# Retiming of the side jobs (projections, transposes, gate, rank, output copies) within the attention-and-routing step schedule

A Trainium2 kernel in raw Bass, reviewed for correctness before it was run.

## The reference

~~~python
import numpy as np
import jax
import jax.numpy as jnp
def _softmax(x, axis=-1):
    return jax.nn.softmax(x, axis=axis)
def _gelu(x):
    return jax.nn.gelu(x, approximate=True)
def _silu(x):
    return jax.nn.silu(x)
def _sigmoid(x):
    return jax.nn.sigmoid(x)
def _layernorm(x, axis=-1, eps=1e-05):
    m = jnp.mean(x, axis=axis, keepdims=True)
    v = jnp.var(x, axis=axis, keepdims=True)
    return (x - m) / jnp.sqrt(v + eps)
def _scatter_add(tgt, idx, src, axis=0):
    return tgt.at[idx].add(src)
def _segment_sum(src, seg, n):
    return jax.ops.segment_sum(src, seg, n)
kernel_name = 'mk_lm_tower_d1_tok_ids1024_r4_e93758'
def setup_inputs(seed: int=0):
    np.random.seed(seed)
    _w = jnp.asarray
    def _rec_inputs():
        import jax
        import jax.numpy as jnp
        _rk = jax.random.key(seed)
        x = jax.random.randint(jax.random.fold_in(_rk, 1), (16, 1024), 0, 12564, jnp.int32)
        return x
    x = _rec_inputs()
    def _L0_tok_setup():
        import jax, jax.numpy as jnp
        import numpy as np
        VOCAB = 50257
        NUM_DIM = 256
        BATCH = 4
        SEQ = 1024
        key = jax.random.key(seed)
        k_tok, k_w, k_b = jax.random.split(key, 3)
        tokens = jax.random.randint(k_tok, (BATCH, SEQ), 0, VOCAB)
        weight = jax.random.normal(k_w, (NUM_DIM, VOCAB), dtype=jnp.float32) * 0.02
        bias = jax.random.normal(k_b, (NUM_DIM,), dtype=jnp.float32) * 0.02
        return {'tokens': tokens, 'weight': weight, 'bias': bias}
    _L0_tok_all = _L0_tok_setup()
    _L0_tok_in = {k: v for k, v in _L0_tok_all.items() if k in ('weight', 'bias')}
    del _L0_tok_all
    def _L0_attn_setup():
        import jax, jax.numpy as jnp
        import numpy as np
        EMBED_DIM = 256
        NUM_HEADS = 16
        HEAD_DIM = EMBED_DIM // NUM_HEADS
        SCALE = HEAD_DIM ** (-0.5)
        key = jax.random.key(seed)
        ks = jax.random.split(key, 5)
        B, N, C = (2, 512, EMBED_DIM)
        x = jax.random.normal(ks[0], (B, N, C), dtype=jnp.float32)
        w_qkv = jax.random.normal(ks[1], (3 * C, C), dtype=jnp.float32) * C ** (-0.5)
        b_qkv = jax.random.normal(ks[2], (3 * C,), dtype=jnp.float32) * 0.01
        w_out = jax.random.normal(ks[3], (C, C), dtype=jnp.float32) * C ** (-0.5)
        b_out = jax.random.normal(ks[4], (C,), dtype=jnp.float32) * 0.01
        return {'x': x, 'w_qkv': w_qkv, 'b_qkv': b_qkv, 'w_out': w_out, 'b_out': b_out}
    _L0_attn_all = _L0_attn_setup()
    _L0_attn_in = {k: v for k, v in _L0_attn_all.items() if k in ('w_qkv', 'b_qkv', 'w_out', 'b_out')}
    del _L0_attn_all
    def _L0_ffn_setup():
        import jax, jax.numpy as jnp
        import numpy as np
        D_MODEL = 256
        D_FF = 512
        NUM_EXPERTS = 16
        TOP_K = 2
        CAPACITY_FACTOR = 1.25
        BATCH, SEQ = (4, 512)
        key = jax.random.key(seed)
        k0, k1, k2, k3 = jax.random.split(key, 4)
        x = jax.random.normal(k0, (BATCH, SEQ, D_MODEL), jnp.float32)
        gate_w = jax.random.normal(k1, (NUM_EXPERTS, D_MODEL), jnp.float32) / np.float32(np.sqrt(D_MODEL))
        w1 = jax.random.normal(k2, (NUM_EXPERTS, D_MODEL, D_FF), jnp.float32) / np.float32(np.sqrt(D_MODEL))
        w2 = jax.random.normal(k3, (NUM_EXPERTS, D_FF, D_MODEL), jnp.float32) / np.float32(np.sqrt(D_FF))
        return {'x': x, 'gate_w': gate_w, 'w1': w1, 'w2': w2}
    _L0_ffn_all = _L0_ffn_setup()
    _L0_ffn_in = {k: v for k, v in _L0_ffn_all.items() if k in ('gate_w', 'w1', 'w2')}
    del _L0_ffn_all
    return {'x': x, 'L0_tok_weight': _L0_tok_in['weight'], 'L0_tok_bias': _L0_tok_in['bias'], 'L0_attn_w_qkv': _L0_attn_in['w_qkv'], 'L0_attn_b_qkv': _L0_attn_in['b_qkv'], 'L0_attn_w_out': _L0_attn_in['w_out'], 'L0_attn_b_out': _L0_attn_in['b_out'], 'L0_ffn_gate_w': _L0_ffn_in['gate_w'], 'L0_ffn_w1': _L0_ffn_in['w1'], 'L0_ffn_w2': _L0_ffn_in['w2']}
def reference(x, L0_tok_weight, L0_tok_bias, L0_attn_w_qkv, L0_attn_b_qkv, L0_attn_w_out, L0_attn_b_out, L0_ffn_gate_w, L0_ffn_w1, L0_ffn_w2):
    import jax
    import jax.numpy as jnp
    def _L0_tok_ref(tokens, weight, bias):
        import jax, jax.numpy as jnp
        import numpy as np
        VOCAB = 50257
        NUM_DIM = 256
        BATCH = 4
        SEQ = 1024
        table = weight.T
        return jnp.take(table, tokens, axis=0) + bias
    def _L0_attn_ref(x, w_qkv, b_qkv, w_out, b_out):
        import jax, jax.numpy as jnp
        import numpy as np
        EMBED_DIM = 256
        NUM_HEADS = 16
        HEAD_DIM = EMBED_DIM // NUM_HEADS
        SCALE = HEAD_DIM ** (-0.5)
        B, N, C = x.shape
        H, D = (NUM_HEADS, HEAD_DIM)
        qkv = x @ w_qkv.T + b_qkv
        qkv = qkv.reshape(B, N, 3, H, D)
        q = qkv[:, :, 0].transpose(0, 2, 1, 3)
        k = qkv[:, :, 1].transpose(0, 2, 1, 3)
        v = qkv[:, :, 2].transpose(0, 2, 1, 3)
        scores = jnp.einsum('bhnd,bhmd->bhnm', q, k) * SCALE
        attn = jax.nn.softmax(scores, axis=-1)
        out = jnp.einsum('bhnm,bhmd->bhnd', attn, v)
        out = out.transpose(0, 2, 1, 3).reshape(B, N, C)
        return out @ w_out.T + b_out
    def _L0_ffn_ref(x, gate_w, w1, w2):
        import jax, jax.numpy as jnp
        import numpy as np
        D_MODEL = 256
        D_FF = 512
        NUM_EXPERTS = 16
        TOP_K = 2
        CAPACITY_FACTOR = 1.25
        BATCH, SEQ = (4, 512)
        B, S, d = x.shape
        T = B * S
        E, K = (NUM_EXPERTS, TOP_K)
        capacity = int(CAPACITY_FACTOR * T * K / E)
        xf = x.reshape(T, d)
        logits = xf @ gate_w.T
        probs = jax.nn.sigmoid(logits)
        top_vals, sel = jax.lax.top_k(probs, K)
        weights = top_vals / (top_vals.sum(-1, keepdims=True) + 1e-06)
        flat_sel = sel.reshape(-1)
        onehot = jax.nn.one_hot(flat_sel, E, dtype=jnp.int32)
        ranks = jnp.take_along_axis(jnp.cumsum(onehot, axis=0), flat_sel[:, None], axis=1)[:, 0] - 1
        valid = ranks < capacity
        sentinel = E * capacity
        slot = jnp.where(valid, flat_sel * capacity + ranks, sentinel)
        x_rep = jnp.repeat(xf, K, axis=0)
        padded = jnp.zeros((sentinel + 1, d), xf.dtype).at[slot].set(x_rep)
        padded = padded[:sentinel].reshape(E, capacity, d)
        h = jax.nn.gelu(jnp.einsum('ecd,edf->ecf', padded, w1), approximate=False)
        out_padded = jnp.einsum('ecf,efd->ecd', h, w2).reshape(sentinel, d)
        gathered = out_padded[jnp.minimum(slot, sentinel - 1)]
        gathered = jnp.where(valid[:, None], gathered, jnp.zeros((), xf.dtype))
        out = (gathered * weights.reshape(-1)[:, None]).reshape(T, K, d).sum(axis=1)
        return out.reshape(B, S, d)
    h = _L0_tok_ref(x, L0_tok_weight, L0_tok_bias)
    h = h + _L0_attn_ref(_layernorm(h, axis=-1), L0_attn_w_qkv, L0_attn_b_qkv, L0_attn_w_out, L0_attn_b_out)
    h = h + _L0_ffn_ref(_layernorm(h, axis=-1), L0_ffn_gate_w, L0_ffn_w1, L0_ffn_w2)
    return h
_drawn_inputs = setup_inputs
def setup_inputs(seed=0):
    import zlib
    import numpy as np
    out = dict(_drawn_inputs(seed))
    spreads = {}
    factors = {'L0_attn_b_qkv': 3.524, 'L0_attn_b_out': 4.326}
    for name, (base, spread) in spreads.items():
        noise = np.random.default_rng([zlib.crc32(name.encode()), seed]).standard_normal(out[name].shape)
        drawn = base * np.exp(spread * noise) if base else spread * noise
        out[name] = jnp.asarray(drawn.astype(out[name].dtype))
    for name, factor in factors.items():
        out[name] = (out[name] * factor).astype(out[name].dtype)
    return out
~~~

## The kernel before

This version passed the check below.

Parts that the change does not touch are left out, as marked.

~~~python
from contextlib import ExitStack
import concourse.bass as bass
from concourse import mybir
P = 128
F32 = mybir.dt.float32
BF16 = mybir.dt.bfloat16
I32 = mybir.dt.int32
U32 = mybir.dt.uint32
ALU = mybir.AluOpType
ACT = mybir.ActivationFunctionType
AX = mybir.AxisListType
EPS = 1e-5
HEADS = 16
HD = 16
G = 4
HG = HEADS // G
C = 256
CC = C // P
N = 1024
NT = N // P
E_ = 16
F = 512
FC = F // P
STEPS = 2 * NT * 2
WIN = G * STEPS
LEAD = 40
KQ = 6 * HD
KS = KQ + 3
Q_TERMS = (0, 0, 0, 1, 1, 2)
K_TERMS = (0, 1, 2, 0, 1, 0)
SC = 2 * STEPS
RING = tuple(i % 3 for i in range(SC - 1)) + (1,)
BT_AT = (13, 15, 17, 19)
OP_AT = (22, 27, 29, 33)
XT_AT = (54, 56, 59, 61)
X2T_AT = (77, 79, 81, 83)
GATE_AT, RANK_AT = 86, 109
def small_work(t):
    if t < 0:
        return None
    g, o = t // STEPS, t % STEPS
    if o == 5:
        return "o_turn", g - 1, 1
    if o in (7, 9):
        return "qk", g + 2, (o - 7) // 2
    if o == 11:
        return "v", g + 2, 0
    if o == 20:
        return "o_turn", g, 0
    if o == 25:
        return "max_turn", g + 1, 0
    for name, at, rel in (("on_turn", BT_AT, -1), ("out", OP_AT, -1), ("x_turn", XT_AT, 1), ("x2_turn", X2T_AT, -1)):
        if t in at:
            return name, 4 * rel, at.index(t)
    if t == GATE_AT:
        return "gate", -4, 0
    if t == RANK_AT:
        return "rank", -4, 0
    return None
def bank_user_before(i):
    return max(k for k in range(i - SC, i) if RING[k % SC] == RING[i])
def is_int(x):
    return isinstance(x, int)
def wait(eng, sem, value, begun=None):
    if not is_int(value) or value > 0:
        if begun is not None and not is_int(value):
            value = eng.to_reg(value)
            eng.wait_ge(begun, 1)
        eng.wait_ge(sem, value)
def attention_and_routing(nc, begun, slot_of, weight_of, dram, NB, CAP):
    SLOTS = E_ * CAP
    ctx = ExitStack()
    with ctx:
        def sb(name, shape, dt=F32):
            return ctx.enter_context(nc.sbuf_tensor(name, shape, dt))
        def sem(name):
            return ctx.enter_context(nc.semaphore(name))
        ident = sb("ident", [P, P])
        ident_bf = sb("ident_bf", [P, P], BF16)
        before_bf = sb("before_bf", [P, P], BF16)
        ones_bf = sb("ones_bf", [P, P], BF16)
        expert_iota = sb("expert_iota", [P, E_])
        minus_half = sb("minus_half", [P, NT])
# ... lines 84 to 140 left out
        s2_ps = ctx.enter_context(nc.psum_tensor("s2_ps", [P, 3, 512], F32))
        s1_ps = ctx.enter_context(nc.psum_tensor("s1_ps", [P, 3, 512], F32))
        o_ps = ctx.enter_context(nc.psum_tensor("o_ps", [P, 512], F32))
        m_ps = ctx.enter_context(nc.psum_tensor("m_ps", [P, 512], F32))
# ... lines 145 to 201 left out
        CONSTS = 10 + 2 * G
        def taken(work, w):
            name, lu, part = work
            u, b = w * G + lu, w + lu // G
            return {
                "o_turn": (on_s, u * 2 + part + 1), "qk": (qk_out, u * 2 + part + 1), "v": (v_s, u + 1),
                "max_turn": (max_rows_s, u + 1), "on_turn": (onT_s, b * 4 + part + 1), "out": (h2_s, b * 4 + part + 1),
                "x_turn": (xT_s, b * 4 + part + 1), "x2_turn": (x2T_s, b * 4 + part + 1), "gate": (gate_s, b + 1),
                "rank": (picked_s, b * 2 + 2),
            }[name]
        def windows(eng, window):
            full = (True, True, True)
            flags = lambda w: (w >= 1, 0 <= w < NB, w + 1 < NB)
            window(-1, flags(-1))
            window(0, flags(0))
            if NB > 2:
                with eng.Fori(1, NB - 1) as w:
                    window(w, full)
            window(NB - 1, flags(NB - 1))
            window(NB, flags(NB))
        def here(flags, lu):
            return flags[lu // G + 1]
        with nc.Block() as block:
            @block.sync
            def _(sp):
                for dst, src in ((wqk, dram["wqk"]), (wv, dram["wv"]), (wo, dram["wo"]), (gw, dram["gw"]), (b_qk, dram["b_qk"])):
                    sp.dma_start(dst.ap(), src).then_inc(loads, 16)
                for dst, src in ((b_tok, dram["b_tok"]), (b_v, dram["b_v"]), (b_o, dram["b_o"])):
                    sp.dma_start(dst[:, :], src.rearrange("(a n) -> a n", a=1).broadcast_to((P, C))).then_inc(loads, 16)
                def window(w, flags):
                    prv, cur, nxt = flags
                    for t in range(WIN):
                        g, o = t // STEPS, t % STEPS
                        if t == 0 and nxt:
                            wait(sp, emb_in, (w + 1) * 16 * NT, begun)
                            sp.dma_start(tok[:, :], dram["tok"][w + 1]).then_inc(tok_in, 16)
                        if is_int(w) and w == 0 and o == 1:
                            if g == 0:
                                sp.wait_ge(consts, CONSTS)
                            rows = SLOTS // G
                            sp.dma_start(
                                dram["slots"][g * rows:(g + 1) * rows, :].rearrange("(p r) c -> p r c", p=P),
                                zeros[:, 0:C].unsqueeze(1).broadcast_to((P, rows // P, C)),
                            ).then_inc(zeroed, 16)
                        if o == 14 and here(flags, g + 2):
                            u, gb, b = w * G + g + 2, (g + 2) % G, w + (g + 2) // G
                            wait(sp, split_s, u * 2 + 2, begun)
                            wait(sp, s2_s, (u - G + 1) * SC, begun)
                            for n in range(6):
                                sp.dma_start(q_stack[gb][n * HD:(n + 1) * HD, :], qk_part[Q_TERMS[n]][0:64, :]).then_inc(stack_in[gb], 16)
                                sp.dma_start(k_stack[gb][n * HD:(n + 1) * HD, :], qk_part[K_TERMS[n]][64:128, :]).then_inc(stack_in[gb], 16)
                        if o == 26 and here(flags, g + 1):
                            wait(sp, max_rows_s, w * G + g + 2, begun)
                            sp.dma_start(q_stack[(g + 1) % G][KQ:KS, :], max_rows[:, :]).then_inc(max_in[(g + 1) % G], 16)
                        if t == OP_AT[-1] + 2 and prv:
                            wait(sp, h2_s, w * 4, begun)
                            sp.dma_start(dram["h2"][w - 1], h2[:, :, :]).then_inc(h2_st, 16)
                windows(sp, window)
                wait(sp, h2_st, 16 * NB, begun)
            @block.gpsimd
            def _(pool):
                pool.memset(begun_mark[:, :], 0.0).then_inc(begun, 1)
                pool.memset(ident[:, :], 0.0).then_inc(consts, 1)
                pool.memset(ident_bf[:, :], 0.0).then_inc(consts, 1)
                pool.memset(ones_bf[:, :], 1.0).then_inc(consts, 1)
                pool.memset(minus_half[:, :], -0.5).then_inc(consts, 1)
                pool.memset(zeros[:, :], 0.0).then_inc(consts, 1)
                pool.memset(carry_bf[:, :], 0.0).then_inc(consts, 1)
                pool.iota(expert_iota[:, :], pattern=[[1, E_]], base=0, channel_multiplier=0,
                          allow_small_or_imprecise_dtypes=True).then_inc(consts, 1)
                pool.wait_ge(consts, 7)
                for m in (ident, ident_bf):
                    pool.affine_select(out=m[:, :], in_=m[:, :], compare_op=ALU.not_equal, fill=1.0, base=0,
                                       pattern=[[-1, P]], channel_multiplier=1).then_inc(consts, 1)
                pool.affine_select(out=before_bf[:, :], in_=ones_bf[:, :], compare_op=ALU.is_gt, fill=0.0, base=0,
                                   pattern=[[1, P]], channel_multiplier=-1).then_inc(consts, 1)
                for g in range(G):
                    pool.memset(v_sb[g][:, :, :, HD:32], 0.0).then_inc(v_init, 1)
                pool.wait_ge(v_init, G)
                for g in range(G):
                    pool.memset(v_sb[g][:, :, :, HD:HD + 1], 1.0).then_inc(consts, 1)
                pool.wait_ge(consts, 10 + G)
                for g in range(G):
                    pool.memset(k_stack[g][KQ:KS, :], 1.0).then_inc(consts, 1)
                pool.wait_ge(consts, CONSTS)
                pool.wait_ge(loads, 16 * 8)
                def layer_norm(src, mv, var, rstd, dst, stat_done, var_done, rstd_done, out_done, b):
                    wait(pool, stat_done, b * (2 * NT) + 2 * NT, begun)
                    pool.tensor_scalar(var, mv[:, :, 1], EPS, None, ALU.add).then_inc(var_done, 1)
                    wait(pool, var_done, b + 1, begun)
                    pool.tensor_tensor(rstd[:, :], var, minus_half[:, :], ALU.pow).then_inc(rstd_done, 1)
                    wait(pool, rstd_done, b + 1, begun)
                    for n in range(NT):
                        pool.tensor_scalar(dst[:, n, :], src[:, n, :], mv[:, n, 0:1], rstd[:, n:n + 1],
                                           ALU.subtract, ALU.mult).then_inc(out_done, 1)
                def window(w, flags):
                    prv, cur, nxt = flags
                    for t in range(WIN):
                        g, o = t // STEPS, t % STEPS
                        if o in (8, 10) and here(flags, g + 2):
                            half, u = (o - 8) // 2, w * G + g + 2
                            cols = slice(512 * half, 512 * half + 512)
                            wait(pool, qk_fulls, u * 2 + half + 1, begun)
                            wait(pool, qk_out, u * 2 + half + 1, begun)
                            pool.tensor_tensor(qk_rest[:, cols], qk_full[:, cols], qk_part[0][:, cols], ALU.subtract).then_inc(split_a, 1)
                            pool.tensor_tensor(qk_part[1][:, cols], qk_full[:, cols], qk_part[0][:, cols], ALU.subtract).then_inc(split_b, 1)
                            wait(pool, split_a, u * 2 + half + 1, begun)
                            wait(pool, split_b, u * 2 + half + 1, begun)
                            pool.tensor_tensor(qk_part[2][:, cols], qk_rest[:, cols], qk_part[1][:, cols], ALU.subtract).then_inc(split_s, 1)
                        if t == OP_AT[-1] + 3:
                            if cur:
                                wait(pool, h2_s, w * 4, begun)
                                pool.tensor_tensor(resid[:, :, :], emb[:, :, :], b_o[:, :].unsqueeze(1).broadcast_to((P, NT, C)),
                                                   ALU.add).then_inc(resid_s, 1)
                            if nxt:
                                wait(pool, tok_in, (w + 1) * 16 + 16, begun)
                                wait(pool, resid_s, w + 1, begun)
                                wait(pool, xn_s, (w + 1) * NT, begun)
                                for n in range(NT):
                                    pool.indirect_dma_start(emb[:, n, :], None, dram["table"],
                                                            bass.IndirectOffsetOnAxis(ap=tok[:, n:n + 1], axis=0)).then_inc(emb_in, 16)
                        if t == 43 and nxt:
                            wait(pool, emb_in, (w + 2) * 16 * NT, begun)
                            pool.tensor_tensor(emb[:, :, :], emb[:, :, :], b_tok[:, :].unsqueeze(1).broadcast_to((P, NT, C)),
                                               ALU.add).then_inc(emb_b, 1)
                        if t == 48 and nxt:
                            wait(pool, x_turn, (w + 1) * 4, begun)
                            layer_norm(emb, mv1, var1_sb[:, :], rstd1, xn, stats1, var1, rstd1_s, xn_s, w + 1)
                        if t == 60 and prv:
                            wait(pool, x2_turn, (w - 1) * 4, begun)
                            wait(pool, sent, (w - 1) * 16 * 2 * NT, begun)
                            layer_norm(h2, mv2, var2_sb[:, :], rstd2, xn2, stats2, var2, rstd2_s, xn2_s, w - 1)
                        if t == RANK_AT + 5 and prv:
                            wait(pool, slots_s, w, begun)
                            pool.wait_ge(zeroed, 16 * G)
                            for n in range(NT):
                                for k in range(2):
                                    pool.indirect_dma_start(dram["slots"], bass.IndirectOffsetOnAxis(ap=slot_at[:, n, k:k + 1], axis=0),
                                                            xn2[:, n, :], None, bounds_check=SLOTS - 1, oob_is_err=False).then_inc(sent, 16)
                pool.wait_ge(consts, CONSTS)
                windows(pool, window)
                pool.wait_ge(zeroed, 16 * G)
                wait(pool, sent, NB * 16 * 2 * NT, begun)
            @block.scalar
            def _(act):
                def window(w, flags):
                    prv, cur, nxt = flags
                    for t in range(WIN):
                        g, o = t // STEPS, t % STEPS
                        if cur:
                            hp = t % 2
                            if hp == 0:
                                wait(act, av_s, w * (WIN // 2) + t // 2 - 1)
                            for i in range(2):
                                act.wait_ge(s2_s, (w * WIN + t) * 2 + i + 1)
                                act.activation(probs[(t // 2) % 2][:, 2 * hp + i, :], s2_ps[:, RING[2 * o + i], :], ACT.Exp,
                                               scale=HD ** -0.5).then_inc(exp_s, 1)
                        for at, lu, nh in ((18, g, 0), (2, g - 1, 1)):
                            if o == at and here(flags, lu):
                                u = w * G + lu
                                act.wait_ge(av_s, u * NT * 2 + nh * NT + NT)
                                wait(act, o_turn, (u - 1) * 2 + nh + 1)
                                act.activation(oT[:, nh, :], o_ps[:, :], ACT.Copy).then_inc(oT_s, 1)
                        work = small_work(t - 1)
                        if work is None or not here(flags, work[1]):
                            continue
                        name, lu, part = work
                        u, b, gb = w * G + lu, w + lu // G, lu % G
                        b_before, g_before = w + (lu - 1) // G, (lu - 1) % G
                        if name == "qk":
                            cols = slice(512 * part, 512 * part + 512)
                            act.wait_ge(qk_s, u * 2 + part + 1)
                            wait(act, split_s, (u - 1) * 2 + part + 1)
                            act.activation(qk_full[:, cols], m_ps[:, :], ACT.Identity, bias=b_qk[:, gb:gb + 1]).then_inc(qk_fulls, 1)
                            wait(act, stack_in[g_before], (b_before + 1) * 192)
                            act.activation(qk_part[0][:, cols], m_ps[:, :], ACT.Identity, bias=b_qk[:, gb:gb + 1]).then_inc(qk_out, 1)
                        elif name == "max_turn":
                            act.wait_ge(max_turn, u + 1)
                            wait(act, max_in[g_before], (b_before + 1) * 16)
                            act.activation(max_rows[:, :], m_bf[0:3 * HG * NT, 0:P], ACT.Copy).then_inc(max_rows_s, 1)
                        elif name in ("x_turn", "on_turn", "x2_turn"):
                            came, went, dst, free, n = {
                                "x_turn": (x_turn, xT_s, xnT, v_turn, b * G),
                                "on_turn": (on_turn, onT_s, turned, gate_mm, b),
                                "x2_turn": (x2_turn, x2T_s, turned, out_mm, b * 4 + 4),
                            }[name]
                            act.wait_ge(came, b * 4 + part + 1)
                            wait(act, free, n)
                            act.activation(dst[:, :, 2 * P * part:2 * P * part + 2 * P],
                                           m_ps[:, :].rearrange("p (c n) -> p c n", c=CC), ACT.Copy).then_inc(went, 1)
                        elif name == "gate":
# ... lines 393 to 399 left out
            def _(dve):
# ... lines 401 to 403 left out
                def statistics(src, stat, mv, stat_done, b, part):
# ... lines 405 to 407 left out
                    for n in (2 * part, 2 * part + 1):
                        dve.bn_aggr(mv[:, n, :], stat[:, n, :]).then_inc(stat_done, 1)
                def choose_experts(b, at):
                    k = b * ROUTE1
                    k2 = k + 2 + 2 * NT
                    if at == 0:
                        dve.wait_ge(gate_s, b + 1)
                        then(dve.tensor_scalar(gate_p[:, :, :], gate_e[:, :, :], 1.0, None, ALU.add), route, k + 1)
                        dve.reciprocal(gate_p[:, :, :], gate_p[:, :, :]).then_inc(route, 1)
                    elif at in (1, 2, 3, 4):
                        wait(dve, route, k + 2, begun)
                        for n in (2 * at - 2, 2 * at - 1):
                            dve.max(top8[:, n, :], gate_p[:, n, :]).then_inc(route, 1)
                    elif at in (5, 6, 7, 8):
                        wait(dve, route, k + 2 + NT, begun)
                        for n in (2 * at - 10, 2 * at - 9):
                            dve.max_index(top8_at[:, n, :], top8[:, n, :], gate_p[:, n, :]).then_inc(route, 1)
                    elif at == 9:
                        dve.wait_ge(route, k2)
                        then(dve.tensor_tensor(gsum[:, :], top8[:, :, 0], top8[:, :, 1], ALU.add), route, k2 + 1)
                        dve.tensor_scalar(gsum[:, :], gsum[:, :], 1e-6, None, ALU.add).then_inc(route, 1)
                    elif at == 10:
                        dve.wait_ge(route, k2 + 2)
                        then(dve.reciprocal(gsum[:, :], gsum[:, :]), route, k2 + 3)
                        dve.tensor_tensor(weight2[:, :, :], top8[:, :, 0:2], gsum[:, :].unsqueeze(2).broadcast_to((P, NT, 2)),
                                          ALU.mult).then_inc(route, 1)
                        dve.tensor_copy(sel[:, :, :], top8_at[:, :, 0:2]).then_inc(route, 1)
                    elif at == 11:
                        dve.wait_ge(route, k2 + 5)
                        for i in range(2):
                            dve.tensor_tensor(hot[i][:, :, :], expert_iota[:, :].unsqueeze(1).broadcast_to((P, NT, E_)),
                                              sel[:, :, i:i + 1].broadcast_to((P, NT, E_)), ALU.is_equal).then_inc(route, 1)
                    elif at == 12:
                        dve.wait_ge(route, k2 + 7)
                        wait(dve, rank_mm, b)
                        dve.tensor_tensor(hot_bf[:, :, :], hot[0][:, :, :], hot[1][:, :, :], ALU.add).then_inc(route, 1)
                def give_slots(b, at):
                    k = b * ROUTE2
                    if at == 0:
                        dve.wait_ge(rank_mm, b + 1)
                        ranks = m_ps[:, 0:NT * E_].rearrange("p (n e) -> p n e", n=NT)
                        for i in range(2):
                            dve.tensor_tensor(picked[i][:, :, :], ranks, hot[i][:, :, :], ALU.mult).then_inc(picked_s, 1)
                    elif at == 1:
                        dve.wait_ge(picked_s, b * 2 + 2)
                        for i in range(2):
                            dve.tensor_reduce(rank[:, :, i], picked[i][:, :, :], AX.X, ALU.add).then_inc(route2, 1)
                        dve.tensor_reduce(hot_sum[:, :], hot_bf[:, :, :].rearrange("p n e -> p e n"), AX.X, ALU.add).then_inc(route2, 1)
                    elif at == 2:
                        dve.wait_ge(route2, k + 3)
                        dve.tensor_tensor(carry_bf[:, :], carry_bf[:, :], hot_sum[:, :], ALU.add).then_inc(route2, 1)
                        dve.tensor_scalar(valid[:, :, :], rank[:, :, :], float(CAP), None, ALU.is_lt).then_inc(route2, 1)
                        dve.scalar_tensor_tensor(slot[:, :, :], sel[:, :, :], float(CAP), rank[:, :, :], ALU.mult, ALU.add).then_inc(route2, 1)
                    elif at == 3:
                        dve.wait_ge(route2, k + 6)
                        then(dve.scalar_tensor_tensor(slot[:, :, :], slot[:, :, :], float(SLOTS), valid[:, :, :], ALU.subtract, ALU.mult), route2, k + 7)
                        wait(dve, sent, b * 16 * 2 * NT)
                        dve.tensor_scalar(slot_at[:, :, :], slot[:, :, :], float(SLOTS), None, ALU.add).then_inc(slots_s, 1)
                    elif at == 4:
                        cols = bass.ds(b * 2 * NT, 2 * NT)
                        dve.tensor_scalar(slot_of[:, cols], slot[:, :, :].rearrange("p n k -> p (n k)"), float(SLOTS), float(SLOTS - 1), ALU.add, ALU.min)
                        dve.tensor_tensor(weight_of[:, cols], weight2[:, :, :].rearrange("p n k -> p (n k)"),
                                          valid[:, :, :].rearrange("p n k -> p (n k)"), ALU.mult).then_inc(route2, 1)
                        dve.wait_ge(route2, k + 8)
                def window(w, flags):
                    prv, cur, nxt = flags
                    for t in range(WIN):
                        g, o = t // STEPS, t % STEPS
                        ahead = t + LEAD
                        lu, step = ahead // STEPS, ahead % STEPS
                        if here(flags, lu):
                            u = w * G + lu
                            if step == 0:
                                wait(dve, neg_s, (u - 1) * 5 + 1)
                            for half in range(2):
                                dve.wait_ge(s1_s, u * 64 + step * 2 + half + 1)
                                dve.tensor_reduce(half_max[:, step, half:half + 1], s1_ps[:, RING[2 * step + half], :], AX.X, ALU.max).then_inc(s1_max, 1)
                            if step == STEPS - 1:
                                k = u * 5
# ... lines 487 to 492 left out
                                dve.tensor_tensor(neg_part[:, 2, :], neg_rest[:, :], neg_part[:, 1, :], ALU.subtract).then_inc(neg_s, 1)
                        if t - 2 in OP_AT and prv:
                            part = OP_AT.index(t - 2)
                            dve.wait_ge(h2_s, (w - 1) * 4 + part + 1)
                            if part == 0:
                                wait(dve, xn2_s, (w - 1) * NT)
                            statistics(h2, stat2, mv2, stats2, w - 1, part)
                        if 45 <= t < 49 and nxt:
                            dve.wait_ge(emb_b, w + 2)
                            if t == 45:
                                wait(dve, xn_s, (w + 1) * NT)
                            statistics(emb, stat1, mv1, stats1, w + 1, t - 45)
                        if GATE_AT + 1 < t <= GATE_AT + 14 and prv:
                            choose_experts(w - 1, t - GATE_AT - 2)
                        if RANK_AT + 1 < t <= RANK_AT + 5 and prv:
                            give_slots(w - 1, t - RANK_AT - 1)
                        work = small_work(t - 1)
                        if work is None or not here(flags, work[1]):
                            continue
                        name, lu, part = work
                        u, b, gb = w * G + lu, w + lu // G, lu % G
                        if name == "o_turn":
                            dve.wait_ge(o_turn, u * 2 + part + 1)
# ... lines 516 to 542 left out
            def _(pe):
# ... lines 544 to 549 left out
                def do_small(work, w):
                    name, lu, part = work
                    u, b, gb = w * G + lu, w + lu // G, lu % G
                    if name == "o_turn":
                        pe.wait_ge(oT_s, u * 2 + part + 1)
                        for n in range(4):
                            last = pe.transpose(m_ps[:, n * P:(n + 1) * P], oT[:, part, n * P:(n + 1) * P], ident[:, :])
                        last.then_inc(o_turn, 1)
                    elif name == "qk":
                        if part == 0:
                            pe.wait_ge(xT_s, b * 4 + 4)
# ... lines 561 to 582 left out
                    elif name == "out":
                        pe.wait_ge(onT_s, b * 4 + part + 1)
                        for n in range(2):
                            at = (2 * part + n) * P
                            for c in range(CC):
                                last = pe.matmul(m_ps[:, C * n:C * n + C], turned[:, c, at:at + P], wo[:, c, :],
                                                 start=(c == 0), stop=(c == CC - 1))
                        last.then_inc(out_mm, 1)
# ... lines 591 to 597 left out
                    elif name == "rank":
# ... lines 599 to 604 left out
                        pe.matmul(m_ps[:, 0:NT * E_], ones_bf[:, :], carry_bf[:, :].unsqueeze(1).broadcast_to((P, NT, E_)),
                                  start=False, stop=True).then_inc(rank_mm, 1)
                def window(w, flags):
                    prv, cur, nxt = flags
                    before = ("max_turn", 0, 0) if cur else ("o_turn", -1, 0) if prv else None
                    for t in range(WIN):
                        ahead = t + LEAD
                        lu, step = ahead // STEPS, ahead % STEPS
                        g, o = t // STEPS, t % STEPS
                        nh, mt, hp = o // 16, (o % 16) // 2, o % 2
                        if here(flags, lu) and step == 0:
                            pe.wait_ge(stack_in[lu % G], (w + lu // G + 1) * 192)
                        if cur and o == 0:
                            pe.wait_ge(max_in[g], (w + 1) * 16)
                        for i in range(2):
                            if here(flags, lu):
                                u, gb = w * G + lu, lu % G
                                hh, n = step // NT, step % NT
                                wait(pe, s1_max, (w + 3) * (G * SC) + ((lu - 3 * G) * SC + bank_user_before(2 * step + i) + 1))
                                pe.matmul(s1_ps[:, RING[2 * step + i], :], q_stack[gb][0:KQ, hh * N + n * P:hh * N + n * P + P],
                                          k_stack[gb][0:KQ, hh * N + i * 512:hh * N + i * 512 + 512],
                                          start=True, stop=True).then_inc(s1_s, 1)
                            if cur:
                                hh = 2 * hp + i
                                wait(pe, exp_s, (w * G + g) * SC + bank_user_before(2 * o + i) + 1)
                                pe.matmul(s2_ps[:, RING[2 * o + i], :], k_stack[g][0:KS, hh * N + mt * P:hh * N + mt * P + P],
                                          q_stack[g][0:KS, hh * N + nh * 512:hh * N + nh * 512 + 512],
                                          start=True, stop=True).then_inc(s2_s, 1)
                        lp = (t - 1) // 2 - 1
                        if t % 2 == 1 and (cur if lp >= 0 else prv):
                            q = w * (WIN // 2) + lp
                            g, mt = (lp // 16) % G, lp % NT
# ... lines 637 to 645 left out
                        work = small_work(t)
                        if work is not None and here(flags, work[1]):
                            if before is not None:
                                wait(pe, *taken(before, w))
# ... lines 650 to 654 left out
def experts(nc, begun, dram, CAP):
    TE = 5
    ST = CAP // TE
    SB = ST // P
    YB = (SB + 1) // 2
    PAIRS = E_ // 2
    NI = E_ * TE
    assert ST * TE == CAP and SB * P == ST and ST <= 512
    ctx = ExitStack()
    with ctx:
        def sb(name, shape, dt=F32):
            return ctx.enter_context(nc.sbuf_tensor(name, shape, dt))
        def sem(name):
            return ctx.enter_context(nc.semaphore(name))
# ... lines 669 to 675 left out
        turn_ps = ctx.enter_context(nc.psum_tensor("turn_ps", [P, CC, 512], F32))
        hid_ps = ctx.enter_context(nc.psum_tensor("hid_ps", [P, FC, 512], F32))
        y_ps = ctx.enter_context(nc.psum_tensor("y_ps", [P, 2, 512], F32))
# ... lines 679 to 693 left out
        with nc.Block() as block:
# ... lines 695 to 701 left out
            def _(sp):
# ... lines 703 to 710 left out
                def body(j, first, last):
                    for k in range(2 * TE):
                        i = j * (2 * TE) + k
                        if not (last and k >= 2 * TE - 2):
                            wait(sp, turn_mm, i + 1, begun)
                            load_rows(i + 2, k % 2)
                        if k % TE == 1 and not (last and k > TE):
                            wait(sp, y_mm, (i - 1) * YB, begun)
                            load_w(j * 2 + k // TE + 1, (k // TE + 1) % 2)
# ... lines 720 to 735 left out
            def _(dve):
# ... lines 737 to 740 left out
                def body(j, first, last):
                    for k in range(2 * TE):
                        i = j * (2 * TE) + k
                        if not (last and k == 2 * TE - 1):
                            copy_turned(i + 1, (k + 1) % 2)
                        if not (first and k == 0):
                            wait(dve, y_st[(k - 1) % 2], stored_before(j, k - 1) * 16)
                            for q in range(YB):
# ... lines 749 to 752 left out
                def stored_before(j, k):
                    return j * TE + (k // 2)
                copy_turned(0, 0)
                pairs(dve, body)
# ... lines 757 to 763 left out
            def _(pe):
# ... lines 765 to 788 left out
                def body(j, first, last):
                    for k in range(2 * TE):
# ... lines 791 to 793 left out
                        first_product(i, k % 2, k // TE)
                        if not (last and k == 2 * TE - 1):
                            nth = j * TE + (k + 1) // 2 + 1
                            turn(i + 1, (k + 1) % 2, nth)
                        if not (first and k == 0):
                            second_product(i - 1, (k - 1) % 2, ((k - 1) // TE) % 2)
                pe.wait_ge(mask, 2)
# ... lines 801 to 803 left out
def combine(nc, begun, slot_of, weight_of, dram, NB):
    H = 2
    T = NT // H
    ctx = ExitStack()
    with ctx:
        def sb(name, shape, dt=F32):
            return ctx.enter_context(nc.sbuf_tensor(name, shape, dt))
        def sem(name):
            return ctx.enter_context(nc.semaphore(name))
        at = [sb(f"at{h}", [P, T * 2], I32) for h in range(H)]
        got = [sb(f"got{h}", [P, T, 2, C]) for h in range(H)]
        acc = [sb(f"acc{h}", [P, T, C]) for h in range(H)]
# ... lines 816 to 825 left out
        with nc.Block() as block:
# ... lines 827 to 834 left out
            def _(pool):
                def fetch(b):
                    for h in range(H):
                        wait(pool, got_in[h], b * 16 * 2 * T, begun)
                        cols = bass.ds(b * (2 * NT) + h * 2 * T, 2 * T)
                        pool.tensor_copy(at[h][:, :], slot_of[:, cols]).then_inc(at_s, 1)
                        wait(pool, at_s, b * H + h + 1, begun)
                        wait(pool, acc_s, (b * H + h - H + 1) * T, begun)
                        for n in range(T):
                            for k in range(2):
                                i = 2 * n + k
                                pool.indirect_dma_start(got[h][:, n, k, :], None, dram["outs"],
                                                        bass.IndirectOffsetOnAxis(ap=at[h][:, i:i + 1], axis=0)).then_inc(got_in[h], 16)
                rows(pool, fetch)
            @block.vector
# ... lines 850 to 871 left out
def lm_tower(nc, a, NB):
    CAP = int(1.25 * NB * N * 2 / E_)
    SLOTS = E_ * CAP
    ST = CAP // 5
    h2 = nc.dram_tensor("h2_rows", (NB * N, C), F32).ap()
    slots = nc.dram_tensor("slot_rows", (SLOTS, C), F32).ap()
    outs = nc.dram_tensor("expert_rows", (SLOTS, C), F32).ap()
# ... lines 879 to 888 left out
    with ExitStack() as ctx:
        begun = ctx.enter_context(nc.semaphore("begun"))
        slot_of = ctx.enter_context(nc.sbuf_tensor("slot_of", [P, NB * 2 * NT], I32))
        weight_of = ctx.enter_context(nc.sbuf_tensor("weight_of", [P, NB * 2 * NT], F32))
# ... lines 893 to 911 left out
def kernel(**inputs):
# ... lines 913 to 918 left out
    a = {name: nc.dram_tensor("in_" + name, v.shape, mybir.dt.from_np(v.dtype), kind="ExternalInput").ap() for name, v in arrays.items()}
    a["out"] = nc.dram_tensor("out_rows", (nb * N, C), F32, kind="ExternalOutput").ap()
# ... lines 921 to 924 left out
~~~

## The change

The attention pipeline runs 128 steps per window, and TensorE fits small side jobs between the score matmuls, all passing through the one bank `m_ps`. The probability-times-V products fall on odd steps, so this version moves every side job to an even step. That way no TensorE step carries both an AV group and a side job. The positions that follow these jobs move with them: the pool split, the max-row DMA and the ScalarE copy of `o_ps` into `oT`.

~~~diff
--- before.py
+++ after.py
@@ -29,26 +29,26 @@
 Q_TERMS = (0, 0, 0, 1, 1, 2)
 K_TERMS = (0, 1, 2, 0, 1, 0)
 SC = 2 * STEPS
 RING = tuple(i % 3 for i in range(SC - 1)) + (1,)
-BT_AT = (13, 15, 17, 19)
-OP_AT = (22, 27, 29, 33)
-XT_AT = (54, 56, 59, 61)
-X2T_AT = (77, 79, 81, 83)
-GATE_AT, RANK_AT = 86, 109
+BT_AT = (14, 16, 18, 20)
+OP_AT = (24, 28, 30, 32)
+XT_AT = (56, 60, 62, 64)
+X2T_AT = (78, 80, 82, 84)
+GATE_AT, RANK_AT = 88, 110
 def small_work(t):
     if t < 0:
         return None
     g, o = t // STEPS, t % STEPS
-    if o == 5:
+    if o == 6:
         return "o_turn", g - 1, 1
-    if o in (7, 9):
-        return "qk", g + 2, (o - 7) // 2
-    if o == 11:
+    if o in (8, 10):
+        return "qk", g + 2, (o - 8) // 2
+    if o == 12:
         return "v", g + 2, 0
-    if o == 20:
+    if o == 22:
         return "o_turn", g, 0
-    if o == 25:
+    if o == 26:
         return "max_turn", g + 1, 0
     for name, at, rel in (("on_turn", BT_AT, -1), ("out", OP_AT, -1), ("x_turn", XT_AT, 1), ("x2_turn", X2T_AT, -1)):
         if t in at:
             return name, 4 * rel, at.index(t)
@@ -249,9 +249,9 @@
                             wait(sp, s2_s, (u - G + 1) * SC, begun)
                             for n in range(6):
                                 sp.dma_start(q_stack[gb][n * HD:(n + 1) * HD, :], qk_part[Q_TERMS[n]][0:64, :]).then_inc(stack_in[gb], 16)
                                 sp.dma_start(k_stack[gb][n * HD:(n + 1) * HD, :], qk_part[K_TERMS[n]][64:128, :]).then_inc(stack_in[gb], 16)
-                        if o == 26 and here(flags, g + 1):
+                        if o == 27 and here(flags, g + 1):
                             wait(sp, max_rows_s, w * G + g + 2, begun)
                             sp.dma_start(q_stack[(g + 1) % G][KQ:KS, :], max_rows[:, :]).then_inc(max_in[(g + 1) % G], 16)
                         if t == OP_AT[-1] + 2 and prv:
                             wait(sp, h2_s, w * 4, begun)
@@ -297,10 +297,10 @@
                 def window(w, flags):
                     prv, cur, nxt = flags
                     for t in range(WIN):
                         g, o = t // STEPS, t % STEPS
-                        if o in (8, 10) and here(flags, g + 2):
-                            half, u = (o - 8) // 2, w * G + g + 2
+                        if o in (9, 11) and here(flags, g + 2):
+                            half, u = (o - 9) // 2, w * G + g + 2
                             cols = slice(512 * half, 512 * half + 512)
                             wait(pool, qk_fulls, u * 2 + half + 1, begun)
                             wait(pool, qk_out, u * 2 + half + 1, begun)
                             pool.tensor_tensor(qk_rest[:, cols], qk_full[:, cols], qk_part[0][:, cols], ALU.subtract).then_inc(split_a, 1)
@@ -355,9 +355,9 @@
                             for i in range(2):
                                 act.wait_ge(s2_s, (w * WIN + t) * 2 + i + 1)
                                 act.activation(probs[(t // 2) % 2][:, 2 * hp + i, :], s2_ps[:, RING[2 * o + i], :], ACT.Exp,
                                                scale=HD ** -0.5).then_inc(exp_s, 1)
-                        for at, lu, nh in ((18, g, 0), (2, g - 1, 1)):
+                        for at, lu, nh in ((20, g, 0), (4, g - 1, 1)):
                             if o == at and here(flags, lu):
                                 u = w * G + lu
                                 act.wait_ge(av_s, u * NT * 2 + nh * NT + NT)
                                 wait(act, o_turn, (u - 1) * 2 + nh + 1)
~~~

## The check

The check is the build for the chip, then a run in the instruction-level simulator with its race detector on. The run must end, and the outputs must be finite and agree with the reference within bounds. The ways it can end:

A. it passes
B. a data race: two accesses to the same memory (SBUF, PSUM or DRAM) that nothing orders, a PSUM bank conflict among them
C. a semaphore race: a wait that different increments can meet, or an increment or clear that is not ordered with a wait and can change what the wait sees
D. deadlock or hang: instructions wait on each other for ever, whether the build finds the cycle, the simulator stops, or the run times out
E. NaN or inf turns up in an output or on the way
F. wrong values: finite, but they differ from the reference by more than the check allows
G. a read of memory that was never written or still holds another tile's data, or an access out of bounds
H. the build refuses the kernel: no space, an operand or instruction that the hardware rules do not allow, or a check of the builder such as low-precision accumulation
I. the chip stops the program with an error

## The review, before the run

**Slot table.** The per-group offsets are now 6, 8, 10, 12, 22 and 26, repeated every 32 steps. The window lists are 14/16/18/20, 24/28/30/32, 56/60/62/64, 78/80/82/84, 88 and 110. No two coincide. The last job of a window is still `max_turn` at 122, or `o_turn` at 118 when there is no next batch, so the initial `before` in the PE window still names the right job.

**m_ps.** Each job waits on `taken(before, w)`, and its consumer runs on `small_work(t - 1)`. One swap occurs (`max_turn` at 58 now precedes the second `x_turn` at 60), and the chain follows it. Safe.

**qk to stacks.** The jobs run at 8 and 10, the pool splits at 9 and 11, and the DMAs go out at 14. TensorE needs `stack_in` at t = 24. Safe.

**Row maxima.** DVE finishes a head group at o = 23, `max_turn` runs at 26, the DMA goes at 27, and TensorE waits on `max_in` at the next o = 0. Safe.

**x path.** `x_turn` needs `v_turn >= b * G`, which is met by the v job at 44. The jobs run at 56 to 64, and the first qk job that needs them is at 72. Safe.

**Output, gate and rank.** Statistics at 26/30/32/34 precede the layer norm at 60. `choose_experts` covers 90 to 102, before rank at 110. `give_slots` covers 111 to 115, with `slots_s` raised at 114, before the pool scatter at 115. Safe.

**o_ps: least trusted.** This is one `[P, 512]` fp32 tensor, which is one PSUM bank, and both halves `nh` use it. TensorE writes it in the AV groups, with `lp = (t - 1) // 2 - 1` on odd t. ScalarE empties it with `act.activation(oT[:, nh, :], o_ps[:, :], ACT.Copy)`.

For g = 0, half 0 is lp 0 to 7, and the last of these is issued at t = 17. Half 1 starts with lp 8 at t = 19 and overwrites the bank. The AV body is left out, but it must hold an explicit wait on `oT_s` before the first product of a half. Nothing else visible orders the ScalarE read before that overwrite, and the earlier version passed with race detection on.

In the earlier version the copy sat at o = 18. There ScalarE first ran `wait(act, av_s, w * (WIN // 2) + t // 2 - 1)` with the value 8, meaning lp 0 to 7 were done. It then ran the exps of step 18, whose scores precede the t = 19 AV group on TensorE, and then copied. That was the last even step that could work.

The copy now sits at o = 20, after the `if cur:` block of the same step. In window 0 at t = 20:
- ScalarE first waits for `av_s >= 0 + 10 - 1 = 9`. The ninth increment comes from lp 8, the first product of half 1.
- On TensorE, lp 8 at t = 19 waits for `oT_s >= 1`. ScalarE gives that only in the copy after this wait.
- The second wait closes the same cycle. `act.wait_ge(s2_s, (w * WIN + t) * 2 + i + 1)` needs 41, but TensorE has issued only the 40 score matmuls of steps 0 to 19 and sits behind the AV wait.

ScalarE and TensorE therefore wait on each other. DVE, pool and sync then stall behind them.

The other half has the same fault. Its last product, lp 15, is at t = 33, and lp 16 overwrites at t = 35. The copy at o = 4 (t = 36) first needs `av_s >= 17`, which includes lp 16.

Window -1 has `cur` false, so it runs no exps and no AV products and completes. The first stop is in window 0. If the left-out guard were missing, the result would be a race or overwritten sums, never a pass.

**Numerics, shapes, dtypes.** Unchanged.

Chances: A 4%, B 3%, C 1%, D 89%, E 0.5%, F 1.5%, G 0.5%, H 0.4%, I 0.1%.

Forecast: D.

## The result

The version deadlocked.

~~~text
DeadlockException: Deadlock detected!
simulate(): machine quiescent with 49 timeline(s) still parked — deadlock:
  core 0 I-107: parked on SemWait { wait: SyncWait { sync_type: semaphore, id: 128, ant_name: Some("max_rows_s"), wait_mode: sem_ge_imm, wait_value: Some(2), wait_reg: None }, receive_overhead_ns: 0 }
  core 0 I-1115: parked on SemWait { wait: SyncWait { sync_type: semaphore, id: 135, ant_name: Some("av_s"), wait_mode: sem_ge_imm, wait_value: Some(9), wait_reg: None }, receive_overhead_ns: 4 }
  core 0 I-4627: parked on SemWait { wait: SyncWait { sync_type: semaphore, id: 124, ant_name: Some("s1_s"), wait_mode: sem_ge_imm, wait_value: Some(121), wait_reg: None }, receive_overhead_ns: 7 }
  core 0 I-4629: parked on DeviceAcquire { device: Engine { engine: DVE, component: WAIT_STAGE }, role: OTHER, parts: DeviceParts { mask: 65535, mode: 0 } }
  core 0 I-4631: parked on DeviceAcquire { device: Engine { engine: DVE, component: WAIT_STAGE }, role: OTHER, parts: DeviceParts { mask: 65535, mode: 0 } }
  core 0 I-4633: parked on DeviceAcquire { device: Engine { engine: DVE, component: WAIT_STAGE }, role: OTHER, parts: DeviceParts { mask: 65535, mode: 0 } }
  core 0 I-4635: parked on DeviceAcquire { device: Engine { engine: DVE, component: WAIT_STAGE }, role: OTHER, parts: DeviceParts { mask: 65535, mode: 0 } }
  core 0 I-4637: parked on DeviceAcquire { device: Engine { engine: DVE, component: WAIT_STAGE }, role: OTHER, parts: DeviceParts { mask: 65535, mode: 0 } }
  core 0 I-4639: parked on DeviceAcquire { device: Engine { engine: DVE, component: WAIT_STAGE }, role: OTHER, parts: DeviceParts { mask: 65535, mode: 0 } }
  core 0 I-4641: parked on DeviceAcquire { device: Engine { engine: DVE, component: WAIT_STAGE }, role: OTHER, parts: DeviceParts { mask: 65535, mode: 0 } }
  core 0 I-4643: parked on DeviceAcquire { device: Engine { engine: DVE, component: WAIT_STAGE }, role: OTHER, parts: DeviceParts { mask: 65535, mode: 0 } }
  core 0 I-486: parked on SemWait { wait: SyncWait { sync_type: semaphore, id: 113, ant_name: Some("qk_fulls"), wait_mode: sem_ge_imm, wait_value: Some(7), wait_reg: None }, receive_overhead_ns: 8 }
  core 0 I-7725: parked on DeviceAcquire { device: Engine { engine: PE, component: WAIT_STAGE }, role: OTHER, parts: DeviceParts { mask: 65535, mode: 0 } }
  core 0 I-7725: parked on SemWait { wait: SyncWait { sync_type: semaphore, id: 136, ant_name: Some("oT_s"), wait_mode: sem_ge_imm, wait_value: Some(1), wait_reg: None }, receive_overhead_ns: 29 }
[cut]
~~~

## The repair

A later version passed the same check. Against the failing version:

~~~diff
--- before.py
+++ after.py
@@ -350,19 +350,19 @@
                         g, o = t // STEPS, t % STEPS
                         if cur:
                             hp = t % 2
                             if hp == 0:
                                 wait(act, av_s, w * (WIN // 2) + t // 2 - 1)
                             for i in range(2):
                                 act.wait_ge(s2_s, (w * WIN + t) * 2 + i + 1)
                                 act.activation(probs[(t // 2) % 2][:, 2 * hp + i, :], s2_ps[:, RING[2 * o + i], :], ACT.Exp,
                                                scale=HD ** -0.5).then_inc(exp_s, 1)
-                        for at, lu, nh in ((20, g, 0), (4, g - 1, 1)):
+                        for at, lu, nh in ((18, g, 0), (2, g - 1, 1)):
                             if o == at and here(flags, lu):
                                 u = w * G + lu
                                 act.wait_ge(av_s, u * NT * 2 + nh * NT + NT)
                                 wait(act, o_turn, (u - 1) * 2 + nh + 1)
                                 act.activation(oT[:, nh, :], o_ps[:, :], ACT.Copy).then_inc(oT_s, 1)
                         work = small_work(t - 1)
                         if work is None or not here(flags, work[1]):
                             continue
                         name, lu, part = work
~~~

## Why

**The fault.** One changed line causes it: `for at, lu, nh in ((20, g, 0), (4, g - 1, 1)):`. It moves the ScalarE copy of `o_ps` into `oT` two steps later. The AV products that this copy must fit between did not move.

**The arithmetic, window 0.** `STEPS` is 32 and `WIN` is 128. On odd t TensorE takes AV group `lp = (t - 1) // 2 - 1`. Groups 0 to 7 make up half 0, the last of them at t = 17. Group 8, at t = 19, opens half 1 in the same `o_ps` bank.

The body of that block is left out. The tool shows TensorE (I-7725) parked on `oT_s`, wait value 1. The `o_turn` job at t = 22 asks for the same value, but the s1 count below stops TensorE before t = 20, so the parked wait is the one at t = 19. Window -1 and step 4 of window 0 give no `oT_s`, because `here` is false there. The first increment is therefore the copy at t = 20.

- **TensorE.** In code order, t = 19 holds two s1 and two s2 matmuls, and then AV group 8 with its wait for `oT_s` 1. The score matmuls of t = 20 come after that.
- **ScalarE.** In code order, t = 20 holds `wait(act, av_s, w * (WIN // 2) + t // 2 - 1)`, then the two exps, and only then the copy that increments `oT_s`. The first value is 0 + 10 - 1 = 9, exactly the `av_s` value of I-1115. The copy's own AV wait would ask for only 8.

The ninth `av_s` increment needs group 8. Group 8 needs the copy, and the copy sits behind the wait for 9.

**The rest of the message agrees.** Window -1 issues s1 matmuls for t = 88 to 127, which is 80. Window 0 adds 40 through t = 19, making 120. DVE at t = 20 has u = 1 and step 28, so it wants 64 + 56 + 0 + 1 = 121, the printed value. TensorE thus stopped after the score matmuls of t = 19.

Sync wants `max_rows_s` 2 at t = 27. Pool wants `qk_fulls` 7 at t = 41 (u = 3, half 0). Both come from ScalarE work after t = 20. These three engines are victims and take no part in the cycle.

Removing the `av_s` wait alone would not help. The first exp of t = 20 waits for `s2_s` 41, and TensorE has issued 40. That variant was not run.

The copy of half 1 has the same shape. At t = 36 ScalarE would first want `av_s` 17, which counts group 16 at t = 35. The run stopped before it. That group 16 waits for `oT_s` 2 is inferred from the first half.

**The repair.** It puts back `((18, g, 0), (2, g - 1, 1))` and nothing else. At t = 18 ScalarE wants `av_s` 8, supplied by groups 0 to 7, and `s2_s` 37 and 38, issued by TensorE at t = 18. It then copies and raises `oT_s` to 1 before TensorE needs it at t = 19. At t = 34 it wants 16, already issued by t = 33, and copies before group 16.

This is a cure. Every wait stays, and the drain of the bank again comes before, in ScalarE's order, anything that depends on the next half's AV groups.

The other edits remain in the passing version: the even-step job table, the max-row DMA at 27 and the pool split at 9 and 11. They have nothing to do with the deadlock. The evidence does not settle whether the retiming gains any time.

## On a chip

The same program would hang on the chip, since ScalarE and TensorE each wait in program order for an increment that the other issues later. This rests on the code and the two parked waits; the Trainium skill's page "Debugging Trainium Hangs" lists unsatisfiable semaphore waits among the kernel-level causes of hangs.

## The review in hindsight

The review was right on the letter, the engines, the step and the values. The step that decided it was placing the moved copy behind the waits of its own ScalarE step: "The ninth increment comes from lp 8, the first product of half 1." The run printed that 9, and `oT_s` 1 on the other side.

The review inferred the TensorE guard on `oT_s` from the earlier version passing with race detection, as the AV body is left out, and the message confirmed it. It also saw that the `s2_s` wait for 41 closes the same cycle independently; the run parked one wait earlier, so it neither confirms nor refutes that part. The fault claimed for the second half was likewise never reached. No real flaw shows.

## What to carry to other kernels

When a schedule table is shifted, ask of each moved step which producer or consumer it is tied to, and whether that one moved as well. A copy that empties a single accumulator bank between two groups must precede, in its own engine's order, every wait that needs the next group or work queued behind that group. Work out the waits that open the new step as well as the copy's own wait: here the copy's AV wait needed 8, and the wait ahead of it needed 9.
